# A change to a kernel

A Trainium2 kernel in raw Bass. Each change is traced through the code before it is run; then its result is given, and at the end why.

## The inputs

From the reference program:

~~~python
kernel_name = 'mk_xattn_seq_d2_seqx_r8_7dde93'
~~~

The reference program's inputs, by name, type and shape:

~~~text
x: float32 [32, 64, 256]
ctx_2048: float32 [32, 64, 256]
mask_1x1xSxS2_fc1: float32 [1, 1, 64, 64]
mask_Bx1xSxS2_ff1: float32 [32, 1, 64, 64]
L0_xattn_gamma: float32 [64]
L0_xattn_beta: float32 [64]
L0_xattn_Wq: float32 [512, 64]
L0_xattn_bq: float32 [512]
L0_xattn_Wkv: float32 [1024, 64]
L0_xattn_bkv: float32 [1024]
L0_xattn_Wo: float32 [64, 512]
L0_xattn_bo: float32 [64]
L1_xattn_ln1_s: float32 [256]
L1_xattn_ln1_b: float32 [256]
L1_xattn_w_qkv: float32 [256, 768]
L1_xattn_b_qkv: float32 [768]
L1_xattn_w_ao: float32 [256, 256]
L1_xattn_b_ao: float32 [256]
L1_xattn_ln2_s: float32 [256]
L1_xattn_ln2_b: float32 [256]
L1_xattn_w_q: float32 [256, 256]
L1_xattn_b_q: float32 [256]
L1_xattn_w_kv: float32 [256, 512]
L1_xattn_b_kv: float32 [512]
L1_xattn_w_co: float32 [256, 256]
L1_xattn_b_co: float32 [256]
L1_xattn_ln3_s: float32 [256]
L1_xattn_ln3_b: float32 [256]
L1_xattn_w1: float32 [256, 1024]
L1_xattn_b1: float32 [1024]
L1_xattn_w2: float32 [1024, 256]
L1_xattn_b2: float32 [256]
~~~

## The kernel

This version passes the check below. Parts that the changes do not touch are left out, as marked.

~~~python
from contextlib import ExitStack
import concourse.bass as bass
from concourse import mybir
F32 = mybir.dt.float32
F32R = mybir.dt.float32r
ALU = mybir.AluOpType
ACT = mybir.ActivationFunctionType
AX = mybir.AxisListType
P = 128
B, S, D = 32, 64, 256
NP = B // 2
H0, C0 = 8, 64
QT, KT = D // P, D // P
SCALE0 = float(C0) ** -0.5
# ... lines 15 to 17 left out
        self.idx, self.par, self.before = idx, par, before
# ... lines 19 to 41 left out
def layer0(nc, sb, psum, sem, block, x, ctx, gamma, beta, Wq, bq, Wkv, bkv, Wo, bo, x1, w_att):
    wq2 = sb("wq2", [C0, H0, 2, C0], F32)
    wk2 = sb("wk2", [C0, H0, 2, C0], F32)
    wv2 = sb("wv2", [C0, H0, 2, C0], F32)
    wo_nat = sb("wo_nat", [C0, H0 * C0], F32)
    wo2 = sb("wo2", [C0, H0, 2, C0], F32)
    bq_sb = sb("bq_sb", [C0, H0], F32)
    bv_sb = sb("bv_sb", [C0, H0], F32)
    gamma2 = sb("gamma2", [P, 1], F32)
    beta2 = sb("beta2", [P, 1], F32)
    bo2 = sb("bo2", [P, 1], F32)
    a_st = sb("a_st", [P, H0, P], F32R)
    qbias = sb("qbias", [P, H0], F32)
    wvo_hi = sb("wvo_hi", [P, H0 * C0], F32R)
    wvo_lo = sb("wvo_lo", [P, H0 * C0], F32R)
    obias = sb("obias", [P, 1], F32)
# ... lines 58 to 60 left out
    xd = sb("xd", [P, 2, 2, D], F32)
    cd = sb("cd", [P, 2, 2, D], F32)
    xp = sb("xp", [P, 2, D], F32)
    bnst = sb("bnst", [P, 2, 6], F32)
    mv = sb("mv", [P, 2, 2], F32)
    mvm = sb("mvm", [P, 2, 2], F32)
    dev = sb("dev", [P, 2], F32)
    dev2 = sb("dev2", [P, 2], F32)
    veps = sb("veps", [P, 2], F32)
    rstd = sb("rstd", [P, 2], F32)
    s1 = sb("s1", [P, 2], F32)
    ms1 = sb("ms1", [P, 2], F32)
    s2 = sb("s2", [P, 2], F32)
    xh = sb("xh", [P, 2, 2, D], F32R)
    xn = sb("xn", [P, 2, D], F32)
    xl = sb("xl", [P, 2, 2, D], F32R)
    cs = sb("cs", [P, 2, 2, D], F32R)
    c1 = sb("c1", [P, 2, 2, D], F32R)
    qh = sb("qh", [P, 2, H0, 2, D], F32R)
    ql = sb("ql", [P, 2, 2, H0, D], F32R)
    vw = sb("vw", [P, 2, 2, KT, H0, C0 + 1], F32)
    pt = sb("pt", [P, 2, KT, D], F32)
    nmax = sb("nmax", [P, 2, H0, QT], F32)
    nmaxt = sb("nmaxt", [H0 * QT, 2, P], F32R)
    rden = sb("rden", [P, 2, 2, QT], F32)
    yn = sb("yn", [P, 2, 4, 2, QT, C0], F32)
    ysum = sb("ysum", [P, 2, 4, QT, C0], F32)
    ot = sb("ot", [P, 2, QT, 2, C0], F32)
    T = [psum[:, 0], psum[:, 1]]
    M = [psum[:, 2], psum[:, 3]]
    J = [psum[:, 4], psum[:, 5]]
# ... lines 92 to 98 stand in the diff
    s_c = [sem("ctx_loaded0"), sem("ctx_loaded1")]
    s_xp = [sem("xres_loaded0"), sem("xres_loaded1")]
    s_bn, s_mv, s_st = sem("bn_done"), sem("row_stats"), sem("sample_stats")
    s_dev, s_dev2, s_veps = sem("dev_done"), sem("dev2_done"), sem("var_eps")
    s_aff, s_xh, s_xn, s_xl = sem("affine"), sem("x_high"), sem("x_norm"), sem("x_low")
    s_cs, s_c1, s_csl = sem("ctx_high"), sem("ctx_high_ones"), sem("ctx_low")
    s_q, s_qh, s_ql = sem("q_projected"), sem("q_high"), sem("q_low")
    s_s, s_max = sem("scores_for_max"), sem("max_taken")
    s_mt, s_mtc, s_row = sem("max_transposed"), sem("max_rounded"), [sem("max_row0"), sem("max_row1")]
    s_v, s_vw = sem("v_projected"), sem("v_copied")
    s_t, s_exp, s_pv = sem("scores"), sem("probs"), sem("weighted")
    s_rden, s_yn, s_ysum = sem("denominators"), sem("normalised"), sem("heads_summed")
    s_tick = sem("wait_carrier")
    s_ot, s_x1 = sem("out_transposed"), sem("x1_ready")
# ... lines 113 to 128 stand in the diff
                sp.dma_start(xd[half, p.par], x[bass.ds(p.idx * 2, 2)].rearrange("n c s -> c n s")
                             ).then_inc(s_x[p.par], 16)
            for copy in range(2):
                half = slice(64 * copy, 64 * copy + 64)
                sp.dma_start(cd[half, p.par], ctx[bass.ds(p.idx * 2, 2)].rearrange("n c s -> c n s")
                             ).then_inc(s_c[p.par], 16)
        def max_row(p, n):
            sp.wait_ge(s_mtc, p.idx * 2 + n + 1)
            sp.dma_start(ql[C0:C0 + 1, p.par, n].rearrange("a h (t q) -> a (h t) q", t=QT).bitcast(F32),
                         nmaxt[:, n].bitcast(F32)).then_inc(s_row[n], 16)
        def step(p):
            if exists(p, 0):
                max_row(p, 1)
                wait(sp, s_x1, p.idx - 1)
                sp.dma_start(xp[:, p.par], x[bass.ds(p.idx * 2, 2)].rearrange("n c s -> (n c) s")
                             ).then_inc(s_xp[p.par], 16)
            if exists(p, 3):
                p3 = p.next(3)
                wait(sp, s_xh, 2 * (p3.idx - 1))
                wait(sp, s_xl, p3.idx - 1)
                wait(sp, s_csl, p3.idx - 1)
                wait(sp, s_c1, p3.idx - 1)
                load(p3)
# ... lines 152 to 158 stand in the diff
    @block.gpsimd
    def _(pool):
        nc.gpsimd.memset(ident[:], 0.0).then_inc(s_const, 1)
        nc.gpsimd.memset(mean64[:], 1.0 / C0).then_inc(s_const, 1)
        nc.gpsimd.memset(neghalf[:], -0.5).then_inc(s_const, 1)
        nc.gpsimd.memset(vw[:, :, :, :, :, C0:C0 + 1], 1.0).then_inc(s_const, 1)
# ... lines 165 to 172 stand in the diff
            wait(pool, s_xn, 2 * p.idx)
            wait(pool, s_xl, p.idx)
            nc.gpsimd.tensor_tensor(rstd[:], veps[:], neghalf[:], ALU.pow).then_inc(s_aff, 1)
            pool.wait_ge(s_aff, 4 * p.idx + 1)
            nc.gpsimd.tensor_tensor(s1[:], rstd[:], gamma2[:].broadcast_to([P, 2]), ALU.mult).then_inc(s_aff, 1)
            pool.wait_ge(s_aff, 4 * p.idx + 2)
            nc.gpsimd.tensor_tensor(ms1[:], s1[:], mvm[:, :, 0], ALU.mult).then_inc(s_aff, 1)
            pool.wait_ge(s_aff, 4 * p.idx + 3)
            nc.gpsimd.tensor_tensor(s2[:], beta2[:].broadcast_to([P, 2]), ms1[:], ALU.subtract).then_inc(s_aff, 1)
            pool.wait_ge(s_aff, 4 * p.idx + 4)
            pool.sem_inc(s_tick, 1)
            for n in range(2):
                nc.gpsimd.tensor_scalar(xn[:, n], xd[:, p.par, n], s1[:, n:n + 1], s2[:, n:n + 1],
                                        ALU.mult, ALU.add).then_inc(s_xn, 1)
            pool.wait_ge(s_xn, 2 * p.idx + 2)
            pool.wait_ge(s_xh, 2 * p.idx + 2)
            wait(pool, s_q, H0 * (p.idx - 1))
            nc.gpsimd.tensor_tensor(xl[:, p.par], xn[:], xh[:, p.par].bitcast(F32), ALU.subtract).then_inc(s_xl, 1)
        def prepare_context(p):
            pool.wait_ge(s_xl, p.idx + 1)
            pool.wait_ge(s_cs, p.idx + 1)
            nc.gpsimd.tensor_tensor(cs[C0:P, p.par], cd[C0:P, p.par], cs[C0:P, p.par].bitcast(F32),
                                    ALU.subtract).then_inc(s_csl, 1)
        def sum_heads(p, n):
            pool.wait_ge(s_yn, 8 * p.idx + 4 * n + 4)
            c = 6 * p.idx + 3 * n
            yv = yn[:, n].rearrange("p a b t c -> p (a b) t c")
            a = ysum[:, n]
            wait(pool, s_ysum, c)
            nc.gpsimd.tensor_tensor(a, yv[:, 0:4], yv[:, 4:8], ALU.add).then_inc(s_ysum, 1)
            pool.wait_ge(s_ysum, c + 1)
            nc.gpsimd.tensor_tensor(a[:, 0:2], a[:, 0:2], a[:, 2:4], ALU.add).then_inc(s_ysum, 1)
            pool.wait_ge(s_ysum, c + 2)
            wait(pool, s_ot, p.idx - 1)
            nc.gpsimd.tensor_tensor(ot[:, p.par, :, n], a[:, 0], a[:, 1], ALU.add).then_inc(s_ysum, 1)
        def step(p):
            if exists(p, 1):
                prepare_context(p.next())
                pool.wait_ge(s_csl, p.idx + 2)
            if exists(p, -1):
                sum_heads(p.next(-1), 1)
            if exists(p, 0):
                sum_heads(p, 0)
            if exists(p, 2):
                prepare_x(p.next(2))
        step(Pair(-2, 0, -1))
        step(Pair(-1, 1, -1))
        run_steps(pool, step, 0, NP - 1, 2, NP - 3)
        sum_heads(Pair(NP - 1, (NP - 1) % 2, (NP - 1) // 2), 1)
    @block.scalar
    def _(act):
        act.wait_ge(s_fold, 1)
# ... lines 225 to 231 stand in the diff
            wait(act, s_q, H0 * (p.idx - 1))
            for n in range(2):
                nc.scalar.activation(xh[:, p.par, n], xd[:, p.par, n], ACT.Identity, bias=s2[:, n:n + 1],
                                     scale=s1[:, n:n + 1]).then_inc(s_xh, 1)
        def context_high(p):
            act.wait_ge(s_c[p.par], 32 * (p.before + 1))
            wait(act, s_v, 4 * (p.idx - 1))
            wait(act, s_s, 16 * (p.idx - 1))
            wait(act, s_t, 16 * (p.idx - 1))
            nc.scalar.copy(cs[:, p.par], cd[:, p.par]).then_inc(s_cs, 1)
        def context_ones(p):
            nc.scalar.copy(c1[0:C0, p.par], cd[0:C0, p.par]).then_inc(s_c1, 1)
        def q_high(p, h):
            act.wait_ge(s_q, H0 * p.idx + h + 1)
            if h == 0:
                wait(act, s_s, 16 * (p.idx - 1))
                wait(act, s_t, 16 * (p.idx - 1))
            nc.scalar.activation(qh[:, p.par, h].rearrange("p n s -> p (n s)"), J[h % 2], ACT.Identity,
                                 bias=qbias[:, h:h + 1]).then_inc(s_qh, 1)
        def v_copy(p, n, kt):
            act.wait_ge(s_v, 4 * p.idx + 2 * n + 2 - kt)
            if n == 0 and kt == 1:
                wait(act, s_pv, 16 * (p.idx - 1))
            nc.scalar.copy(vw[:, p.par, n, kt, :, 0:C0], J[kt].rearrange("p (h c) -> p h c", c=C0)
                           ).then_inc(s_vw, 1)
        def exp(p, u):
            act.wait_ge(s_t, 16 * p.idx + u + 1)
            wait(act, s_pv, 16 * p.idx + u - 1)
            nc.scalar.activation(pt[:, u % 2].rearrange("p t q -> p (t q)"), T[u % 2], ACT.Exp
                                 ).then_inc(s_exp, 1)
        def step(p):
            for u in range(16):
                if u < H0 and exists(p, 1):
                    q_high(p.next(), u)
                if exists(p, 0):
                    exp(p, u)
                if u == 0 and exists(p, 1):
                    context_high(p.next())
                if u == 1 and exists(p, 1):
                    context_ones(p.next())
                if u in (11, 12, 13, 14) and exists(p, 1):
                    v_copy(p.next(), (u - 11) // 2, 1 - (u - 11) % 2)
# ... lines 274 to 279 stand in the diff
    def _(dve):
# ... lines 281 to 297 stand in the diff
            for n in range(2):
                nc.vector.bn_stats(bnst[:, n], xd[:, p.par, n]).then_inc(s_bn, 1)
            dve.wait_ge(s_bn, 2 * p.idx + 2)
            wait(dve, s_st, 2 * p.idx)
            wait(dve, s_dev, 2 * p.idx)
            dve.sem_inc(s_tick, 1)
            for n in range(2):
                nc.vector.bn_aggr(mv[:, n], bnst[:, n]).then_inc(s_mv, 1)
        def deviation(p):
            dve.wait_ge(s_st, 2 * p.idx + 1)
            wait(dve, s_aff, 4 * p.idx)
            wait(dve, s_veps, p.idx)
            wait(dve, s_dev2, p.idx)
            nc.vector.tensor_copy(mvm[:], Y[0][:, STATS:STATS + 4].rearrange("p (n k) -> p n k", k=2)).then_inc(s_dev, 1)
            dve.wait_ge(s_dev, 2 * p.idx + 1)
            dve.wait_ge(s_mv, 2 * p.idx + 2)
            nc.vector.tensor_tensor(dev[:], mv[:, :, 0], mvm[:, :, 0], ALU.subtract).then_inc(s_dev, 1)
            dve.wait_ge(s_dev, 2 * p.idx + 2)
            nc.vector.tensor_tensor(dev2[:], dev[:], dev[:], ALU.mult).then_inc(s_dev2, 1)
        def variance(p):
            dve.wait_ge(s_st, 2 * p.idx + 2)
            nc.vector.scalar_tensor_tensor(veps[:], Y[0][:, STATS:STATS + 2], EPS, mvm[:, :, 1], ALU.add, ALU.add
                                           ).then_inc(s_veps, 1)
        def q_low(p, h):
            dve.wait_ge(s_qh, H0 * p.idx + h + 1)
            if h == 0:
                wait(dve, s_t, 16 * (p.idx - 1))
            nc.vector.scalar_tensor_tensor(ql[0:C0, p.par, :, h], J[h % 2][0:C0].rearrange("p (n s) -> p n s", n=2),
                                           qbias[0:C0, h:h + 1], qh[0:C0, p.par, h].bitcast(F32),
                                           ALU.add, ALU.subtract).then_inc(s_ql, 1)
        def maximum(p, k):
# ... lines 329 to 332 left out
            nc.vector.tensor_reduce(out=nmax[:, n, h], in_=M[k % 2].rearrange("p (t k) -> p t k", t=QT),
                                    op=ALU.max, axis=AX.X, negate=True).then_inc(s_max, 1)
        def round_max(p, n):
            dve.wait_ge(s_mt, 2 * p.idx + n + 1)
            wait(dve, s_row[n], 16 * p.idx)
            nc.vector.tensor_copy(nmaxt[:, n], J[0][0:H0 * QT, 0:P]).then_inc(s_mtc, 1)
        def normalise(p, g):
# ... lines 340 to 342 left out
            yb = Y[g % 2][:, 0:2 * QT * (C0 + 1)].rearrange("p (b t c) -> p b t c", t=QT, c=C0 + 1)
            nc.vector.reciprocal(rden[:, g % 2], yb[:, :, :, C0]).then_inc(s_rden, 1)
            dve.wait_ge(s_rden, 8 * p.idx + g + 1)
            if a == 0:
                wait(dve, s_ysum, 6 * (p.idx - 1) + 3 * n + 1)
            nc.vector.tensor_tensor(yn[:, n, a], yb[:, :, :, 0:C0], bc(rden[:, g % 2], 3, C0), ALU.mult
                                    ).then_inc(s_yn, 1)
        def residual(p):
            dve.wait_ge(s_ot, p.idx + 1)
            dve.wait_ge(s_xp[p.par], 16 * (p.before + 1))
            nc.vector.scalar_tensor_tensor(x1[:, p.idx], J[1][:, 0:D], obias[:], xp[:, p.par], ALU.add, ALU.add
                                           ).then_inc(s_x1, 1)
        def step(p):
            for u in range(16):
                if u == 1 and exists(p, 0):
                    round_max(p, 1)
                if u < H0 and exists(p, 1):
                    q_low(p.next(), u)
                if u == 0 and exists(p, -1):
                    normalise(p.next(-1), 7)
                if u == 9 and exists(p, -1):
                    residual(p.next(-1))
                if u == 12 and exists(p, 3):
                    row_stats(p.next(3))
                if u == 3 and exists(p, 2):
                    deviation(p.next(2))
                if u == 7 and exists(p, 2):
                    variance(p.next(2))
                if u % 2 == 1 and u > 1 and exists(p, 0):
                    normalise(p, u // 2 - 1)
                for k in MAX_UNITS[u]:
                    if exists(p, 1):
                        maximum(p.next(), k)
# ... lines 376 to 382 stand in the diff
        residual(Pair(NP - 1, (NP - 1) % 2, (NP - 1) // 2))
# ... lines 384 to 407 stand in the diff
                wait(pe, s_veps, p.idx)
                mm(Y[0][:, STATS:STATS + 4], mean64[:], mv[0:C0].rearrange("p n k -> p (n k)"), start=True, stop=True
                   ).then_inc(s_st, 1)
            else:
                pe.wait_ge(s_dev2, p.idx + 1)
                mm(Y[0][:, STATS:STATS + 2], mean64[:], dev2[0:C0], start=True, stop=True).then_inc(s_st, 1)
        def project_q(p, h):
            if h == 0:
                pe.wait_ge(s_xl, p.idx + 1)
                pe.wait_ge(s_xh, 2 * p.idx + 2)
                wait(pe, s_vw, 4 * p.idx)
            else:
                wait(pe, s_ql, H0 * p.idx + h - 1)
            if h == 2:
                wait(pe, s_mtc, 2 * p.idx)
            mm(J[h % 2], a_st[:, h], xh[:, p.par].rearrange("p n s -> p (n s)"), start=True, stop=False)
            mm(J[h % 2], a_st[:, h], xl[:, p.par].rearrange("p n s -> p (n s)"), start=False, stop=True
               ).then_inc(s_q, 1)
        def scores_for_max(p, k):
            n, h = k // H0, k % H0
            if k == 0:
                pe.wait_ge(s_csl, p.idx + 1)
            if n == 0:
                pe.wait_ge(s_qh, H0 * p.idx + h + 1)
            wait(pe, s_max, 16 * p.idx + k - 1)
            for qt in range(QT):
                last = mm(M[k % 2][:, qt * D:(qt + 1) * D], qh[:, p.par, h, n, qt * P:(qt + 1) * P], cs[:, p.par, n],
                          start=True, stop=True)
            last.then_inc(s_s, 1)
        def transpose_max(p, n):
            pe.wait_ge(s_max, 16 * p.idx + 8 * n + 8)
            nc.tensor.transpose(J[0][0:H0 * QT, 0:P], nmax[:, n].rearrange("p h t -> p (h t)"), ident[:]
                                ).then_inc(s_mt, 1)
        def project_v(p, n, kt):
# ... lines 442 to 448 left out
            keys = slice(kt * P, (kt + 1) * P)
            mm(J[kt], cs[:, p.par, n, keys], wvo_hi[:], start=True, stop=False)
            mm(J[kt], cs[:, p.par, n, keys], wvo_lo[:], start=False, stop=True).then_inc(s_v, 1)
        def scores(p, u):
# ... lines 453 to 459 left out
            for kt in range(KT):
                keys = slice(kt * P, (kt + 1) * P)
                out = T[u % 2][:, kt * D:(kt + 1) * D]
                mm(out, cs[:, p.par, n, keys], qh[:, p.par, h, n], start=True, stop=False)
                last = mm(out, c1[:, p.par, n, keys], ql[:, p.par, n, h], start=False, stop=True)
            last.then_inc(s_t, 1)
        def weigh(p, u):
# ... lines 467 to 473 left out
            for qt in range(QT):
                at = (u % 2 * QT + qt) * (C0 + 1)
                out = Y[u // 2 % 2][:, at:at + C0 + 1]
                for kt in range(KT):
                    last = mm(out, pt[:, u % 2, kt, qt * P:(qt + 1) * P], vw[:, p.par, n, kt, h],
                              start=(kt == 0), stop=(kt == KT - 1))
            last.then_inc(s_pv, 1)
        def transpose_out(p):
            pe.wait_ge(s_ysum, 6 * p.idx + 6)
            for qt in range(QT):
                last = nc.tensor.transpose(J[1][:, qt * P:(qt + 1) * P],
                                           ot[:, p.par, qt].rearrange("q n c -> q (n c)"), ident[:])
            last.then_inc(s_ot, 1)
        def step(p):
            for u in range(16):
                if u < H0 and exists(p, 1):
                    project_q(p.next(), u)
                if u == 0 and exists(p, -1):
                    weigh(p.next(-1), 15)
                if u == 1 and exists(p, 0):
                    if exists(p, 1):
                        pe.wait_ge(s_ql, H0 * (p.idx + 1) + 1)
                    pe.wait_ge(s_vw, 4 * (p.idx + 1))
                    transpose_max(p, 1)
                if u == 2 and exists(p, 2):
                    stats(p.next(2), 0)
                if u == 6 and exists(p, 2):
                    stats(p.next(2), 1)
                if u == 9 and exists(p, -1):
                    pe.wait_ge(s_ql, H0 * (p.idx + 2 if exists(p, 1) else NP))
                    pe.wait_ge(s_vw, 4 * (p.idx + 1))
                    transpose_out(p.next(-1))
                if exists(p, 0):
                    scores(p, u)
                    if u > 0:
                        weigh(p, u - 1)
                for k in MAX_UNITS[u]:
                    if exists(p, 1):
                        scores_for_max(p.next(), k)
                if u == 11 and exists(p, 1):
                    pe.wait_ge(s_ql, H0 * (p.idx + 2))
                    transpose_max(p.next(), 0)
# ... lines 516 to 521 stand in the diff
        pe.wait_ge(s_x1, NP - 1)
        transpose_out(Pair(NP - 1, (NP - 1) % 2, (NP - 1) // 2))
    return s_x1
NH, HD = 16, D // 16
G = D // P
FF = 4 * D
SCALE1 = float(HD) ** -0.5
TOK = 2 * S
class Attention:
    def __init__(self, name, sb, sem, cross):
        cols = 2 * D if cross else D
        self.cross = cross
        self.bnst = sb(name + "_bnst", [P, 6], F32)
        self.mv = sb(name + "_mv", [P, 2], F32)
        self.veps = sb(name + "_veps", [P, 1], F32)
        self.rstd = sb(name + "_rstd", [P, 1], F32)
        self.xc = sb(name + "_xc", [P, D], F32)
        self.hh = sb(name + "_hh", [P, cols], F32R)
        self.hl = sb(name + "_hl", [P, cols], F32R)
        self.qs = sb(name + "_qs", [P, G, TOK], F32)
        self.q8 = sb(name + "_q8", [P, G, 2, 8, S], F32)
        self.kT = sb(name + "_kT", [P, G, TOK], F32)
        self.vz = sb(name + "_vz", [P, 2, 2, D], F32)
        self.t = sb(name + "_t", [P, 2, 8, S], F32)
        self.nmax = sb(name + "_nmax", [P, 2, 8], F32)
        self.den = sb(name + "_den", [P, 2, 8], F32)
        self.rden = sb(name + "_rden", [P, 2, 8], F32)
        self.pT = sb(name + "_pT", [P, 8, P], F32)
        self.yh = sb(name + "_yh", [P, G, TOK], F32R)
        self.yl = sb(name + "_yl", [P, G, TOK], F32R)
        self.xb = sb(name + "_xb", [P, D], F32)
# ... lines 553 to 558 left out
class AttentionWeights:
# ... lines 560 to 581 left out
    def load(self, sp):
        for dst, src in self.loads:
            sp.dma_start(dst, src, allow_slow_non_contiguous=True).then_inc(self.loaded, 16)
class MlpWeights:
# ... lines 586 to 607 left out
    def load(self, sp):
        for dst, src in self.loads:
            sp.dma_start(dst, src, allow_slow_non_contiguous=True).then_inc(self.loaded, 16)
def split_high(nc, raw, hi, scale):
    if scale is None:
        return nc.scalar.copy(hi, raw)
    return nc.scalar.activation(hi, raw, ACT.Copy, scale=scale)
def split_low(nc, raw, hi, lo, scale):
    if scale is None:
        return nc.vector.tensor_tensor(lo, raw, hi.bitcast(F32), ALU.subtract)
    return nc.vector.scalar_tensor_tensor(lo, raw, scale, hi.bitcast(F32), ALU.mult, ALU.subtract)
def layer1_attentions(nc, sb, psum, sem, block, ctx, cross_mask, w, w_mlp, x1):
# ... lines 620 to 640 left out
    QK, V, T = psum[:, 4], psum[:, 5], psum[:, 6]
    YO = psum[:, 7]
    s_const, s_hi, s_lo = sem("const1_set"), sem("w1_high"), sem("w1_low")
# ... lines 644 to 646 left out
    def in_steps(eng, half, after):
        def step(i):
            half(SELF, f2=at(i, 0), b1=at(i, -1), f1=at(i, -2), sm=at(i, -3), b2=at(i, -4))
            half(CROSS, f2=at(i, -2), b1=at(i, -3), f1=at(i, 1), sm=at(i, 0), b2=at(i, -1))
# ... lines 651 to 668 left out
    def _(sp):
        def load(p):
            wait(sp, CROSS.done["transposed"], p)
            sp.dma_start(ctok[:], ctx[bass.ds(p * 2, 2)].rearrange("n t f -> (n t) f")).then_inc(s_ctx, 16)
            wait(sp, CROSS.done["masked"], 2 * p)
            wait(sp, s_ma, p)
            for h2 in range(2):
                sp.dma_start(m_cross[S * h2:S * h2 + S],
                             cross_mask[bass.ds(p * 2, 2), 0].rearrange("n q k -> q n k")).then_inc(s_cm, 16)
        load(0)
        w_mlp.load(sp)
        load(1)
        with sp.Fori(2, NP) as p:
            load(p)
    @block.gpsimd
    def _(pool):
        nc.gpsimd.memset(ident[:], 0.0).then_inc(s_const, 1)
        nc.gpsimd.memset(mask8[:], 1.0).then_inc(s_const, 1)
        nc.gpsimd.memset(neghalf[:], -0.5).then_inc(s_const, 1)
        pool.wait_ge(s_const, 3)
        nc.gpsimd.affine_select(out=ident[:], in_=ident[:], compare_op=ALU.not_equal, fill=1.0, base=0,
                                pattern=[[-1, P]], channel_multiplier=1).then_inc(s_const, 1)
        nc.gpsimd.affine_select(out=mask8[:], in_=mask8[:], compare_op=ALU.is_ge, fill=0.0, base=0,
                                pattern=[[-HD, 8]], channel_multiplier=1).then_inc(s_const, 1)
        pool.wait_ge(s_const, 5)
        nc.gpsimd.affine_select(out=mask8[:], in_=mask8[:], compare_op=ALU.is_ge, fill=0.0, base=HD - 1,
                                pattern=[[HD, 8]], channel_multiplier=-1).then_inc(s_const, 1)
        pool.wait_ge(w.loaded, 16 * len(w.loads))
        nc.gpsimd.tensor_scalar(ma_self[:], m_self[:], 1e4, -1e4, ALU.mult, ALU.add).then_inc(s_const, 1)
        def after(i):
            if i == -1:
                for a in (SELF, CROSS):
                    nc.gpsimd.memset(a.vz[:], 0.0).then_inc(s_vz0, 1)
                pool.wait_ge(s_const, 7)
        def half(a, f2, b1, f1, sm, b2):
            done, o = a.done, other(a)
            if sm is not None:
                for n in range(2):
# ... lines 707 to 710 left out
                    nc.gpsimd.tensor_tensor(o.t[:, n], o.t[:, n], bc(term, 1, 8), ALU.add
# ... lines 712 to 716 left out
            if f2 is not None:
                pool.wait_ge(done["qs"], 2 * f2 + 2)
                wait(pool, done["s"], 2 * f2)
                for n in range(2):
                    q_n = bc(a.qs[:, 1, S * n:S * n + S], 1, 8)
                    nc.gpsimd.tensor_tensor(a.q8[:, 1, n], q_n, bc(mask8[:], 2, S), ALU.mult).then_inc(done["q8_g1"], 1)
                if a.cross:
# ... lines 724 to 726 left out
                    nc.gpsimd.tensor_scalar(ma_cross[:], m_cross[:], 1e4, -1e4, ALU.mult, ALU.add).then_inc(s_ma, 1)
            if b1 is not None:
# ... lines 729 to 731 left out
                nc.gpsimd.tensor_tensor(a.xb[:], x1[:, b1], bias_out[:, 1 if a.cross else 0], ALU.add
                                        ).then_inc(done["xb"], 1)
        in_steps(pool, half, after)
    @block.scalar
    def _(act):
        def split(first, last):
            for raw, hi, _, scale in pieces[first:last]:
                split_high(nc, raw, hi, scale).then_inc(s_hi, 1)
        act.wait_ge(w.loaded, 16 * len(w.loads))
        split(0, 2)
        def after(i):
# ... lines 743 to 750 left out
            if NP <= i < NP + 4:
                raw, hi, _, scale = w_mlp.pieces[i - NP]
                split_high(nc, raw, hi, scale).then_inc(w_mlp.high, 1)
        def half(a, f2, b1, f1, sm, b2):
# ... lines 755 to 769 left out
            if b1 is not None:
                for n in range(2):
# ... lines 772 to 774 left out
                    nc.scalar.copy(a.pT[:, 4 * n:4 * n + 4].rearrange("p a q -> p (a q)"), PB[:, n]).then_inc(done["pT"], 1)
# ... lines 776 to 782 left out
            if f1 is not None:
                act.wait_ge(o.done["transposed"], f1 + 1)
                wait(act, o.done["v"], f1)
                nc.scalar.copy(o.hh[:], T[:, 0:o.hh.shape[1]]).then_inc(o.done["hh"], 1)
# ... lines 787 to 793 left out
            if f2 is not None:
                act.wait_ge(done["v"], f2 + 1)
                wait(act, done["y"], f2)
                for n in range(2):
                    for hp2 in range(2):
                        src = V[S * n:S * n + S, 0:D].rearrange("k (gj a h d) -> k gj a h d", a=2, h=2, d=HD)[:, :, hp2]
                        dst = a.vz[S * hp2:S * hp2 + S, n].rearrange("k h (gj a c d) -> k gj a c h d", a=2, c=2, d=HD)
                        for h2 in range(2):
                            nc.scalar.copy(dst[:, :, hp2, h2, h2], src[:, :, h2]).then_inc(done["vz"], 1)
        in_steps(act, half, after)
    @block.vector
    def _(dve):
        def split(first, last):
            for n in range(first, last):
                raw, hi, lo, scale = pieces[n]
                dve.wait_ge(s_hi, n + 1)
                split_low(nc, raw, hi, lo, scale).then_inc(s_lo, 1)
        dve.wait_ge(w.loaded, 16 * len(w.loads))
        dve.wait_ge(s_const, 7)
        def after(i):
            if i == -1:
                split(0, 3)
                dve.wait_ge(s_b, 1)
                nc.vector.tensor_tensor(bias1[:], V[:, 0:3 * G], bias1[:], ALU.add).then_inc(s_bf, 1)
                nc.vector.tensor_tensor(bias2[:, 0:G], V[:, 16:16 + G], bias2[:, 0:G], ALU.add).then_inc(s_bf, 1)
                dve.wait_ge(s_bf, 2)
                nc.vector.tensor_scalar(bias1[:, 0:G], bias1[:, 0:G], SCALE1, None, ALU.mult).then_inc(s_bf, 1)
                nc.vector.tensor_scalar(bias2[:, 0:G], bias2[:, 0:G], SCALE1, None, ALU.mult).then_inc(s_bf, 1)
# ... lines 822 to 824 left out
            if NP <= i < NP + 4:
                raw, hi, lo, scale = w_mlp.pieces[i - NP]
                dve.wait_ge(w_mlp.high, i - NP + 1)
                split_low(nc, raw, hi, lo, scale).then_inc(w_mlp.low, 1)
        def half(a, f2, b1, f1, sm, b2):
            done, o, bias = a.done, other(a), (bias2 if a.cross else bias1)
            odone = o.done
            if f1 is not None:
# ... lines 833 to 843 left out
                nc.vector.tensor_scalar(o.veps[:], o.mv[:, 1:2], EPS, None, ALU.add).then_inc(odone["veps"], 1)
            if sm is not None:
                for n in range(2):
# ... lines 847 to 852 left out
                    if n == 0:
                        dve.wait_ge(odone["nmax"], 2 * sm + 1)
                        nc.vector.tensor_tensor(o.t[:, 0], o.t[:, 0], bc(o.nmax[:, 0], 2, S), ALU.add
                                                ).then_inc(odone["shifted"], 1)
            if f1 is not None:
                dve.wait_ge(odone["rstd"], f1 + 1)
                wait(dve, odone["transposed"], f1)
                nc.vector.tensor_scalar(o.xc[:], x1[:, f1], o.mv[:, 0:1], o.rstd[:], ALU.subtract, ALU.mult
                                        ).then_inc(odone["xc"], 1)
            if f2 is not None:
                dve.wait_ge(done["qs"], 2 * f2 + 1)
                wait(dve, done["s"], 2 * f2)
                for n in range(2):
                    q_n = bc(a.qs[:, 0, S * n:S * n + S], 1, 8)
                    nc.vector.tensor_tensor(a.q8[:, 0, n], q_n, bc(mask8[:], 2, S), ALU.mult).then_inc(done["q8_g0"], 1)
            if b2 is not None:
                dve.wait_ge(odone["o"], b2 + 1)
                dve.wait_ge(odone["xb"], b2 + 1)
                nc.vector.tensor_tensor(x1[:, b2], YO[:, D:2 * D], o.xb[:], ALU.add).then_inc(odone["x"], 1)
            if sm is not None:
                dve.wait_ge(odone["exp"], 2 * sm + 1)
                wait(dve, odone["rden"], 2 * sm)
                nc.vector.tensor_reduce(out=o.den[:, 0], in_=o.t[:, 0], op=ALU.add, axis=AX.X).then_inc(odone["den"], 1)
                dve.wait_ge(odone["den"], sm + 1)
                for n in range(2):
# ... lines 878 to 881 left out
                    nc.vector.tensor_tensor(o.t[:, n], o.t[:, n], bc(o.rden[:, n], 2, S), ALU.mult
                                            ).then_inc(odone["probs"], 1)
            if f1 is not None:
                dve.wait_ge(odone["hh"], f1 + 1)
                wait(dve, odone["v"], f1)
                nc.vector.tensor_tensor(o.hl[:], T[:, 0:o.hl.shape[1]], o.hh[:].bitcast(F32), ALU.subtract
                                        ).then_inc(odone["hl"], 1)
            if b1 is not None:
                for g in range(G):
                    dve.wait_ge(done["yh"], 2 * b1 + 2)
                    wait(dve, done["o"], b1)
                    nc.vector.scalar_tensor_tensor(a.yl[:, g], YO[:, g * TOK:(g + 1) * TOK],
                                                   bias[:, 2 * G + g:2 * G + g + 1], a.yh[:, g].bitcast(F32),
                                                   ALU.add, ALU.subtract).then_inc(done["yl"], 1)
            if f2 is not None:
                wait(dve, done["p_transposed"], 2 * f2)
                for n in range(2):
# ... lines 899 to 902 left out
                    nc.vector.tensor_tensor(a.t[:, n], SB[:, n].rearrange("p (h k) -> p h k", k=S), bc(mask, 1, 8),
                                            ALU.mult).then_inc(done["masked"], 1)
        in_steps(dve, half, after)
    @block.tensor
    def _(pe):
        mm = nc.tensor.matmul
        pe.wait_ge(w.loaded, 16 * len(w.loads))
        pe.wait_ge(s_const, 7)
        def after(i):
            if i == -1:
                for at_col, raw, n, blocks in ((0, w.qkv, 0, 3 * G), (16, w.cq, 1, G)):
                    for m in range(blocks):
                        for kt in range(G):
                            last = mm(V[:, at_col + m:at_col + m + 1], raw[:, kt, m * P:(m + 1) * P],
# ... lines 917 to 922 left out
            if i == NP + 1:
                pe.wait_ge(w_mlp.loaded, 16 * len(w_mlp.loads))
                pe.wait_ge(CROSS.done["hl"], NP)
                for m in range(FF // P):
                    for kt in range(G):
                        last = mm(w_mlp.product[:, m:m + 1], w_mlp.w1_raw[:, kt, m * P:(m + 1) * P],
                                  w_mlp.lnb[:, kt:kt + 1], start=(kt == 0), stop=(kt == G - 1))
                last.then_inc(w_mlp.multiplied, 1)
        def three(out, pairs):
            n = len(pairs)
            for k, ((lh, ll), (rh, rl)) in enumerate(pairs):
                mm(out, lh, rh, start=(k == 0), stop=False)
                mm(out, ll, rh, start=False, stop=False)
                last = mm(out, lh, rl, start=False, stop=(k == n - 1))
            return last
        def half(a, f2, b1, f1, sm, b2):
            done, o = a.done, other(a)
            if f2 is not None:
# ... lines 941 to 943 left out
                for m in range(2 * G):
                    pairs = []
                    for kt in range(G):
                        src = D if a.cross and m >= G else 0
                        cols = slice(src + kt * TOK, src + (kt + 1) * TOK)
# ... lines 949 to 957 left out
            if b2 is not None:
                pe.wait_ge(o.done["yl"], 2 * b2 + 2)
                hi, lo = (wco_hi, wco_lo) if o.cross else (wao_hi, wao_lo)
                pairs = [((o.yh[:, g], o.yl[:, g]), (hi[:, g], lo[:, g])) for g in range(G)]
# ... lines 962 to 971 left out
            if f2 is not None:
# ... lines 973 to 975 left out
                for kt in range(G):
                    src = D if a.cross else 0
                    cols = slice(src + kt * TOK, src + (kt + 1) * TOK)
# ... lines 979 to 982 left out
            if f1 is not None:
                wait(pe, done["hl"], before(o, f1))
                wait(pe, o.done["hl"], f1)
                if o.cross:
                    pe.wait_ge(s_ctx, 16 * (f1 + 1))
                    for kt in range(G):
                        nc.tensor.transpose(T[:, D + kt * TOK:D + (kt + 1) * TOK], ctok[:, kt * P:(kt + 1) * P], ident[:])
                pe.wait_ge(o.done["xc"], f1 + 1)
                for kt in range(G):
                    last = nc.tensor.transpose(T[:, kt * TOK:(kt + 1) * TOK], o.xc[:, kt * P:(kt + 1) * P], ident[:])
                last.then_inc(o.done["transposed"], 1)
            if b1 is not None:
# ... lines 995 to 998 left out
                for n in range(2):
                    for g in range(G):
                        for jj in range(2):
                            for h2 in range(2):
                                at_f = g * P + jj * S
                                last = mm(YO[S * jj:S * jj + S, g * TOK + n * S:g * TOK + (n + 1) * S],
# ... lines 1005 to 1007 left out
            if f2 is not None:
# ... lines 1009 to 1011 left out
                for g in range(G):
                    for n in range(2):
                        pe.wait_ge(done["q8_g1" if g else "q8_g0"], 2 * f2 + n + 1)
                        for r in range(4):
                            hp = 4 * g + r
                            last = mm(SB[:, n, hp * S:(hp + 1) * S],
# ... lines 1018 to 1021 left out
        in_steps(pe, half, after)
def layer1_mlp(nc, sb, psum, sem, block, w, x1, out):
    NG, GT = NP // 2, 2 * TOK
    M = FF // P
# ... lines 1026 to 1036 left out
    gf = sb("mlp_gelu", [P, M, GT], F32)
    gh = sb("mlp_gelu_high", [P, 2, M, GT], F32R)
    gl = sb("mlp_gelu_low", [P, 2, M, GT], F32R)
    res = sb("mlp_result", [P, 2, 2, D], F32)
    H = psum[:, 0:4]
    T, O = psum[:, 4], psum[:, 5]
    s_const, s_bf = sem("const2_set"), sem("bias1_folded")
# ... lines 1044 to 1051 left out
    def _(sp):
        def step(q):
            if exists(q, 0, NG):
                sp.wait_ge(s_res, q.idx + 1)
                sp.dma_start(out[bass.ds(q.idx * 4, 4)].rearrange("(i n) c s -> (n c) i s", n=2), res[:, q.par]
                             ).then_inc(s_out[q.par], 16)
        run_steps(sp, step, 0, NG - 1, 2, 5)
        for par in range(2):
            sp.wait_ge(s_out[par], 16 * NG // 2)
    @block.gpsimd
    def _(pool):
        nc.gpsimd.memset(ident[:], 0.0).then_inc(s_const, 1)
        nc.gpsimd.memset(neghalf[:], -0.5).then_inc(s_const, 1)
        pool.wait_ge(s_const, 2)
        nc.gpsimd.affine_select(out=ident[:], in_=ident[:], compare_op=ALU.not_equal, fill=1.0, base=0,
                                pattern=[[-1, P]], channel_multiplier=1).then_inc(s_const, 1)
        pool.wait_ge(s_const, 3)
        pool.wait_ge(w.loaded, 16 * len(w.loads))
        def step(q):
# ... lines 1071 to 1075 left out
            if exists(q, 0, NG):
                wait(pool, s_res, q.idx)
                nc.gpsimd.tensor_tensor(xb[:], x1[:, bass.ds(q.idx * 2, 2)], bc(bias2[:], 1, 2), ALU.add).then_inc(s_xb, 1)
# ... lines 1079 to 1082 left out
    def _(act):
        act.wait_ge(s_bf, 1)
        def step(q):
            if exists(q, 1, NG):
                n = q.next()
                for m in range(M):
# ... lines 1089 to 1094 left out
                    if m % 2 == 1:
                        act.wait_ge(s_g, 8 * n.idx + m + 1)
                        wait(act, s_o, 2 * (n.idx - 1))
                        nc.scalar.copy(gh[:, n.par, m - 1:m + 1], gf[:, m - 1:m + 1]).then_inc(s_gh, 1)
            if exists(q, 2, NG):
# ... lines 1100 to 1102 left out
                nc.scalar.copy(hh[:].rearrange("p k t -> p (k t)"), T).then_inc(s_hh, 1)
# ... lines 1104 to 1107 left out
    def _(dve):
        dve.wait_ge(w.multiplied, 1)
        nc.vector.tensor_tensor(bias1[:], w.product, bias1[:], ALU.add).then_inc(s_bf, 1)
        def norm(n):
# ... lines 1112 to 1122 left out
            nc.vector.tensor_scalar(veps[:], mv[:, :, 1], EPS, None, ALU.add).then_inc(s_veps, 1)
        def step(q):
            if exists(q, 2, NG):
                norm(q.next(2))
            if exists(q, 1, NG):
                n = q.next()
                for k in range(4):
                    dve.wait_ge(s_gh, 4 * n.idx + k + 1)
                    wait(dve, s_o, 2 * (n.idx - 1))
                    nc.vector.tensor_tensor(gl[:, n.par, 2 * k:2 * k + 2], gf[:, 2 * k:2 * k + 2],
                                            gh[:, n.par, 2 * k:2 * k + 2].bitcast(F32), ALU.subtract).then_inc(s_gl, 1)
# ... lines 1134 to 1137 left out
            if exists(q, 2, NG):
# ... lines 1139 to 1141 left out
                nc.vector.tensor_tensor(hl[:].rearrange("p k t -> p (k t)"), T,
                                        hh[:].rearrange("p k t -> p (k t)").bitcast(F32), ALU.subtract).then_inc(s_hl, 1)
            if exists(q, 0, NG):
# ... lines 1145 to 1147 left out
                nc.vector.tensor_tensor(res[:, q.par].rearrange("p i s -> p (i s)"), O,
                                        xb[:].rearrange("p i s -> p (i s)"), ALU.add).then_inc(s_res, 1)
        def centre(n):
            dve.wait_ge(s_rstd, n.idx + 1)
            wait(dve, s_t, n.idx)
            for k in range(2):
                nc.vector.tensor_scalar(xc[:, k], x1[:, n.idx * 2 + k], mv[:, k, 0:1], rstd[:, k:k + 1], ALU.subtract,
                                        ALU.mult).then_inc(s_xc, 1)
# ... lines 1156 to 1159 left out
    def _(pe):
        mm = nc.tensor.matmul
        pe.wait_ge(s_const, 3)
        pe.wait_ge(w.low, len(w.pieces))
        def step(q):
            if exists(q, 1, NG):
                n = q.next()
                pe.wait_ge(s_hl, n.idx + 1)
                for m in range(M):
# ... lines 1169 to 1171 left out
                    for kt in range(G):
                        hi, lo = w1_hi[:, kt, m * P:(m + 1) * P], w1_lo[:, kt, m * P:(m + 1) * P]
                        mm(o, hi, hh[:, kt], start=(kt == 0), stop=False)
                        mm(o, lo, hh[:, kt], start=False, stop=False)
                        last = mm(o, hi, hl[:, kt], start=False, stop=(kt == G - 1))
                    if m % 2 == 1:
                        last.then_inc(s_h, 1)
            if exists(q, 2, NG):
# ... lines 1180 to 1182 left out
                for k in range(2):
                    for kt in range(G):
                        last = nc.tensor.transpose(T[:, kt * GT + k * TOK:kt * GT + (k + 1) * TOK],
                                                   xc[:, k, kt * P:(kt + 1) * P], ident[:])
                last.then_inc(s_t, 1)
            if exists(q, 0, NG):
                pe.wait_ge(s_gl, 4 * q.idx + 4)
                wait(pe, s_res, q.idx)
                for k in range(2):
                    o = O[:, k * D:(k + 1) * D]
                    tok = slice(k * TOK, (k + 1) * TOK)
                    for m in range(M):
                        mm(o, gh[:, q.par, m, tok], w2_hi[:, m], start=(m == 0), stop=False)
                        mm(o, gh[:, q.par, m, tok], w2_lo[:, m], start=False, stop=False)
                        last = mm(o, gl[:, q.par, m, tok], w2_hi[:, m], start=False, stop=(m == M - 1))
# ... lines 1198 to 1213 left out
                def sem(name):
                    return enter(stack, nc.semaphore, name)
# ... lines 1216 to 1247 left out
~~~

## The check

Each version is built for the chip and then run in the instruction-level simulator with its race detector on. The run must end, and the outputs must be finite and agree with the reference within bounds. A version can fail by a data race, a semaphore race, a deadlock, NaN or inf, wrong values, a read of memory that it has not written, or a refusal by the build. The simulator fills memory that was never written with NaN and refuses most reads of bytes that still belong to an earlier tile. The race detector takes semaphore waits and drains, with what follows from them, as order. Queue order serves between TensorE's matmuls and transposes, except in the row-tile case below; on another engine it does not order a compute instruction's write after an earlier compute instruction's read, whatever the distance. It also counts as data races, when nothing orders them, two engines on one PSUM bank and 32-partition quadrant, reads included; two matmuls from different row tiles of one tiling mode into one bank and quadrant; and two Pool instructions in which different Q7 cores both read or both write the same 16 partitions, the cores being counted from each operand's start partition. A wait on an engine's compute instruction covers its earlier compute instructions. Most reads of SBUF or PSUM bytes last written under another tensor's name are refused, padding included.

## Change 1, to the kernel above

~~~diff
--- before.py
+++ after.py
@@ -92,7 +92,7 @@
     Y = [psum[:, 6], psum[:, 7]]
     STATS = 2 * QT * (C0 + 1)
     MAX_UNITS = [[], [], [0], [1], [2], [3], [4], [5], [6], [7, 8], [9], [10], [11], [12], [13], [14, 15]]
-    s_w, s_const, s_ones = sem("w_loaded"), sem("const_set"), sem("ones_set")
+    s_wqk, s_w, s_const, s_ones = sem("wq_wk_loaded"), sem("w_loaded"), sem("const_set"), sem("ones_set")
     s_wot, s_wot_ev = sem("wo_transposed"), sem("wo_copied")
     s_fold, s_fold_ev, s_fold_lo = sem("folded"), sem("fold_high"), sem("fold_low")
     s_x = [sem("x_loaded0"), sem("x_loaded1")]
@@ -113,16 +113,9 @@
     @block.sync
     def _(sp):
         for copy in range(2):
-            sp.dma_start(wq2[:, :, copy], Wq.rearrange("(h o) c -> o h c", o=C0)).then_inc(s_w, 16)
-            sp.dma_start(wk2[:, :, copy], Wkv[0:H0 * C0].rearrange("(h o) c -> o h c", o=C0)).then_inc(s_w, 16)
-            sp.dma_start(wv2[:, :, copy], Wkv[H0 * C0:].rearrange("(h o) c -> o h c", o=C0)).then_inc(s_w, 16)
-            half = slice(64 * copy, 64 * copy + 64)
-            sp.dma_start(gamma2[half], gamma.rearrange("(c a) -> c a", a=1)).then_inc(s_w, 16)
-            sp.dma_start(beta2[half], beta.rearrange("(c a) -> c a", a=1)).then_inc(s_w, 16)
-            sp.dma_start(bo2[half], bo.rearrange("(c a) -> c a", a=1)).then_inc(s_w, 16)
-        sp.dma_start(wo_nat[:], Wo).then_inc(s_w, 16)
-        sp.dma_start(bq_sb[:], bq.rearrange("(h o) -> o h", o=C0), allow_slow_non_contiguous=True).then_inc(s_w, 16)
-        sp.dma_start(bv_sb[:], bkv[H0 * C0:].rearrange("(h o) -> o h", o=C0), allow_slow_non_contiguous=True).then_inc(s_w, 16)
+            sp.dma_start(wq2[:, :, copy], Wq.rearrange("(h o) c -> o h c", o=C0)).then_inc(s_wqk, 16)
+            sp.dma_start(wk2[:, :, copy], Wkv[0:H0 * C0].rearrange("(h o) c -> o h c", o=C0)).then_inc(s_wqk, 16)
+        sp.dma_start(bq_sb[:], bq.rearrange("(h o) -> o h", o=C0), allow_slow_non_contiguous=True).then_inc(s_wqk, 16)
         def load(p):
             for copy in range(2):
                 half = slice(64 * copy, 64 * copy + 64)
@@ -152,7 +145,16 @@
             if exists(p, 1):
                 max_row(p.next(), 0)
         load(Pair(0, 0, 0))
+        sp.dma_start(wo_nat[:], Wo).then_inc(s_w, 16)
+        for copy in range(2):
+            sp.dma_start(wv2[:, :, copy], Wkv[H0 * C0:].rearrange("(h o) c -> o h c", o=C0)).then_inc(s_w, 16)
+            half = slice(64 * copy, 64 * copy + 64)
+            sp.dma_start(gamma2[half], gamma.rearrange("(c a) -> c a", a=1)).then_inc(s_w, 16)
+            sp.dma_start(beta2[half], beta.rearrange("(c a) -> c a", a=1)).then_inc(s_w, 16)
+            sp.dma_start(bo2[half], bo.rearrange("(c a) -> c a", a=1)).then_inc(s_w, 16)
+        sp.dma_start(bv_sb[:], bkv[H0 * C0:].rearrange("(h o) -> o h", o=C0), allow_slow_non_contiguous=True).then_inc(s_w, 16)
         load(Pair(1, 1, 0))
+        sp.wait_ge(s_ones, 4)
         w_att.load(sp)
         step(Pair(-1, 1, -1))
         run_steps(sp, step, 0, NP - 1, 2, NP - 5)
@@ -165,8 +167,10 @@
         pool.wait_ge(s_const, 1)
         nc.gpsimd.affine_select(out=ident[:], in_=ident[:], compare_op=ALU.not_equal, fill=1.0, base=0,
                                 pattern=[[-1, P]], channel_multiplier=1).then_inc(s_const, 1)
-        pool.wait_ge(s_w, 16 * 15)
         pool.wait_ge(s_const, 5)
+        nc.gpsimd.memset(ql[C0:P, 0].bitcast(F32), 0.0).then_inc(s_ones, 1)
+        pool.wait_ge(s_ones, 4)
+        pool.wait_ge(s_w, 16 * 10)
         def prepare_x(p):
             pool.wait_ge(s_veps, p.idx + 1)
             wait(pool, s_xh, 2 * p.idx)
@@ -225,7 +229,6 @@
         for b in range(2):
             nc.scalar.activation(a_st[:, 4 * b:4 * b + 4], T[b].rearrange("p (h c) -> p h c", c=P), ACT.Copy,
                                  scale=SCALE0).then_inc(s_fold_ev, 1)
-        nc.scalar.copy(wvo_hi[:], M[0]).then_inc(s_fold_ev, 1)
         nc.scalar.activation(qbias[:], M[1][:, 0:H0], ACT.Copy, scale=SCALE0).then_inc(s_fold_ev, 1)
         def prepare_x(p):
             act.wait_ge(s_aff, 4 * p.idx + 4)
@@ -274,6 +277,8 @@
                 if u == 11 and exists(p, 2):
                     prepare_x(p.next(2))
         step(Pair(-2, 0, -1))
+        act.wait_ge(s_fold, 2)
+        nc.scalar.copy(wvo_hi[:], M[0]).then_inc(s_fold_ev, 1)
         step(Pair(-1, 1, -1))
         run_steps(act, step, 0, NP - 1, 2, NP - 3)
     @block.vector
@@ -281,17 +286,7 @@
         nc.vector.memset(c1[C0:P].bitcast(F32), 0.0).then_inc(s_ones, 1)
         dve.wait_ge(s_ones, 1)
         nc.vector.memset(c1[C0:C0 + 1].bitcast(F32), 1.0).then_inc(s_ones, 1)
-        nc.vector.memset(ql[C0:P].bitcast(F32), 0.0).then_inc(s_ones, 1)
-        dve.wait_ge(s_wot, 1)
-        for copy in range(2):
-            nc.vector.tensor_copy(wo2[:, :, copy], J[0][0:C0].rearrange("o (h c) -> o h c", c=C0)).then_inc(s_wot_ev, 1)
-        dve.wait_ge(s_fold_ev, 4)
-        for b in range(2):
-            hi = a_st[C0:P, 4 * b:4 * b + 4]
-            nc.vector.scalar_tensor_tensor(hi, T[b][C0:P].rearrange("p (h c) -> p h c", c=P), SCALE0,
-                                           hi.bitcast(F32), ALU.mult, ALU.subtract).then_inc(s_fold_lo, 1)
-        nc.vector.tensor_tensor(wvo_lo[:], M[0], wvo_hi[:].bitcast(F32), ALU.subtract).then_inc(s_fold_lo, 1)
-        nc.vector.tensor_tensor(obias[:], M[1][:, 32:33], bo2[:], ALU.add).then_inc(s_fold_lo, 1)
+        nc.vector.memset(ql[C0:P, 1].bitcast(F32), 0.0).then_inc(s_ones, 1)
         def row_stats(p):
             dve.wait_ge(s_x[p.par], 32 * (p.before + 1))
             wait(dve, s_mv, 2 * p.idx)
@@ -376,7 +371,18 @@
                 if u == 11 and exists(p, 1):
                     round_max(p.next(), 0)
         row_stats(Pair(0, 0, 0))
+        dve.wait_ge(s_fold_ev, 3)
+        for b in range(2):
+            hi = a_st[C0:P, 4 * b:4 * b + 4]
+            nc.vector.scalar_tensor_tensor(hi, T[b][C0:P].rearrange("p (h c) -> p h c", c=P), SCALE0,
+                                           hi.bitcast(F32), ALU.mult, ALU.subtract).then_inc(s_fold_lo, 1)
+        dve.wait_ge(s_wot, 1)
+        for copy in range(2):
+            nc.vector.tensor_copy(wo2[:, :, copy], J[0][0:C0].rearrange("o (h c) -> o h c", c=C0)).then_inc(s_wot_ev, 1)
         step(Pair(-2, 0, -1))
+        dve.wait_ge(s_fold_ev, 4)
+        nc.vector.tensor_tensor(wvo_lo[:], M[0], wvo_hi[:].bitcast(F32), ALU.subtract).then_inc(s_fold_lo, 1)
+        nc.vector.tensor_tensor(obias[:], Y[1][:, 0:1], bo2[:], ALU.add).then_inc(s_fold_lo, 1)
         step(Pair(-1, 1, -1))
         run_steps(dve, step, 0, NP - 1, 2, NP - 5)
         normalise(Pair(NP - 1, (NP - 1) % 2, (NP - 1) // 2), 7)
@@ -384,24 +390,17 @@
     @block.tensor
     def _(pe):
         mm = nc.tensor.matmul
-        pe.wait_ge(s_w, 16 * 15)
+        pe.wait_ge(s_wqk, 16 * 5)
+        for h in range(H0):
+            mm(T[h // 4][:, h % 4 * P:(h % 4 + 1) * P], wq2[:, h].rearrange("o a c -> o (a c)"),
+               wk2[:, h].rearrange("o a c -> o (a c)"), start=True, stop=True)
+            last = mm(M[1][:, h:h + 1], wk2[:, h].rearrange("o a c -> o (a c)"), bq_sb[:, h:h + 1], start=True, stop=True)
+        last.then_inc(s_fold, 1)
+        pe.wait_ge(s_w, 16 * 10)
         pe.wait_ge(s_const, 5)
         for h in range(H0):
             last = nc.tensor.transpose(J[0][0:C0, h * C0:(h + 1) * C0], wo_nat[:, h * C0:(h + 1) * C0], ident[0:C0, 0:C0])
         last.then_inc(s_wot, 1)
-        for h in range(H0):
-            mm(T[h // 4][:, h % 4 * P:(h % 4 + 1) * P], wq2[:, h].rearrange("o a c -> o (a c)"),
-               wk2[:, h].rearrange("o a c -> o (a c)"), start=True, stop=True)
-            mm(M[1][:, h:h + 1], wk2[:, h].rearrange("o a c -> o (a c)"), bq_sb[:, h:h + 1], start=True, stop=True)
-        pe.wait_ge(s_wot_ev, 2)
-        for h in range(H0):
-            mm(M[0][:, h * C0:(h + 1) * C0], wv2[:, h].rearrange("o a c -> o (a c)"), wo2[:, h, 0], start=True, stop=True)
-        for h in range(H0):
-            last = mm(M[1][:, 32:33], wo2[:, h].rearrange("o a c -> o (a c)"), bv_sb[:, h:h + 1],
-                      start=(h == 0), stop=(h == H0 - 1))
-        last.then_inc(s_fold, 1)
-        pe.wait_ge(s_fold_lo, 4)
-        pe.wait_ge(s_ones, 3)
         def stats(p, k):
             if k == 0:
                 pe.wait_ge(s_mv, 2 * p.idx + 2)
@@ -516,6 +515,15 @@
                 if u in (11, 12, 13, 14) and exists(p, 1):
                     project_v(p.next(), (u - 11) // 2, 1 - (u - 11) % 2)
         step(Pair(-2, 0, -1))
+        pe.wait_ge(s_wot_ev, 2)
+        for h in range(H0):
+            mm(M[0][:, h * C0:(h + 1) * C0], wv2[:, h].rearrange("o a c -> o (a c)"), wo2[:, h, 0], start=True, stop=True)
+        for h in range(H0):
+            last = mm(Y[1][:, 0:1], wo2[:, h].rearrange("o a c -> o (a c)"), bv_sb[:, h:h + 1],
+                      start=(h == 0), stop=(h == H0 - 1))
+        last.then_inc(s_fold, 1)
+        pe.wait_ge(s_fold_lo, 4)
+        pe.wait_ge(s_ones, 4)
         step(Pair(-1, 1, -1))
         run_steps(pe, step, 0, NP - 1, 2, NP - 3)
         weigh(Pair(NP - 1, (NP - 1) % 2, (NP - 1) // 2), 15)
~~~

### Trace

1. The hunks in order.
 - Semaphores: `s_wqk` is added beside `s_w`, `s_const`, `s_ones`.
 - SP head: only wq2, wk2 (two copies each) and bq_sb load first, on `s_wqk`.
 - SP tail: wo_nat, wv2, gamma2, beta2, bo2, bv_sb load after `load(Pair(0, 0, 0))` on `s_w`; `sp.wait_ge(s_ones, 4)` is added.
 - Pool: it gains the memset of `ql[C0:P, 0]` with an increment of `s_ones`, then waits for `s_ones` 4 and `s_w` 160.
 - ACT: the copy to wvo_hi moves after `step(Pair(-2, 0, -1))`, behind `s_fold` 2.
 - DVE head: the ql memset shrinks to parity 1; fold work leaves.
 - DVE tail: fold work goes after `row_stats(Pair(0, 0, 0))` and after step -2; obias now reads Y[1].
 - PE head: the q/k fold runs first on `s_wqk`, then the wo transposes.
 - PE tail: the v/o fold into M[0] and Y[1][:, 0:1] follows step -2, with waits `s_fold_lo` 4 and `s_ones` 4.

2. DMA counts. `s_wqk`: 2 copies × (wq2, wk2) = 4, plus bq_sb = 5, so 80; PE waits `16 * 5`. `s_w`: wo_nat 1, 2 × (wv2, gamma2, beta2, bo2) = 8, bv_sb 1, so 10 and 160; Pool and PE wait `16 * 10`. Both waits ask for the whole total, so no partial fill from DMAs in flight can meet them early.

3. Are the moved weight reads covered? PE reads wq2, wk2, bq_sb after 80. It reads wo_nat, wv2, bv_sb after `pe.wait_ge(s_w, 16 * 10)`. Pool reads gamma2 and beta2 in `prepare_x` after its own wait. DVE reads bo2 after `s_fold_ev` 4, which ACT reaches only past `s_fold` 2, which PE raises only past `s_w`. The chain covers bo2.

4. The fold chain. PE increments `s_fold` on the last M[1] matmul, covering the T[0], T[1] and M[1] writes. ACT makes two a_st evacuations and qbias: `s_fold_ev` = 3. DVE waits 3, reads T[0] and T[1], and makes `s_fold_lo` 2. So ACT and DVE do not touch the T banks together. The transposes go to J[0], bank 4, apart from banks 0, 1 and 3 that ACT reads. DVE takes J[0] after `s_wot` 1 and makes `s_wot_ev` 2.

5. Could the new positions deadlock? DVE copies wo2 before its step -2, so PE's `pe.wait_ge(s_wot_ev, 2)` after step -2 can be met. In step -2, PE runs only `stats(p.next(2), k)` for pair 0, which depends on DVE's row_stats(0) and deviation(0). DVE's fold work before that step needs `s_fold_ev` 3 and `s_wot` 1, both raised by work ahead of PE's step. ACT's step -2 runs prepare_x(0), needing `s_aff` 4 from Pool, which needs `s_veps` 1 from DVE's step -2. After it, ACT needs `s_fold` 2 from PE, whose remaining needs are met. `s_fold_ev` 4 then frees DVE for wvo_lo and obias, `s_fold_lo` reaches 2 + 1 + 1 = 4, and PE proceeds. No cycle.

6. PSUM at the tail. obias accumulates in bank 7 while stats uses bank 6, so the `start=(h == 0)` clear leaves the statistics alone. ACT reads M[0] after `s_fold` 2, and DVE reads it after `s_fold_ev` 4, in turn. PE overwrites M[0] or Y[1] only past `s_fold_lo` 4. That wait closes bank reuse.

7. ql initialisation. Pool writes partitions 64 to 127 of parity 0, DVE those of parity 1: disjoint bytes. SP's max_row writes row C0 of ql after `s_ones` 4; PE reads c1 and ql after `s_ones` 4. The total is DVE 3 + Pool 1 = 4, so these waits name every increment and close. Pool's own wait for 4 needs only DVE's three head memsets, which depend on nothing from Pool unless the next step says otherwise.

8. The remaining waits on `s_ones`. DVE's head reads: `nc.vector.memset(c1[C0:P].bitcast(F32), 0.0).then_inc(s_ones, 1)`, then `dve.wait_ge(s_ones, 1)`, then `memset(c1[C0:C0 + 1]...1.0)`. Is the value 1 still DVE's own? Before, all three increments came from DVE, and the first was its c1 zero fill. Now Pool has `nc.gpsimd.memset(ql[C0:P, 0].bitcast(F32), 0.0).then_inc(s_ones, 1)`. What stands before it is `pool.wait_ge(s_const, 5)`. `s_const` is raised in the printed lines by Pool's four memsets and its affine_select, none of which waits for DVE.

9. Two schedules by hand. If DVE's zero fill ends first, `s_ones` goes 0 to 1 from DVE and the wait means what it should. If Pool reaches its ql memset first, `s_ones` goes 0 to 1 from Pool; DVE's wait passes with the zero fill of c1 partitions 64 to 127 still in flight, and row 64 is written with 1.0 over it. Pool's removed `s_w` wait used to precede any later Pool work, but the new memset sits ahead of the replacement wait. No line orders Pool's increment after DVE's wait, so either increment can meet it. The engines run independently and synchronise only through semaphores, as the Trainium skill states in its architecture overview, so relative timing gives no order.

10. Consequence. The wait for 1 on a semaphore raised by two unordered engines is a semaphore race by the check's definition, even when timing favours DVE and the values come out right. A data race on c1 row 64 follows from it, since the wait was its sole ordering.

11. Remaining places. Pool's memset is F32 in SBUF, legal for that engine. Its affine_select finished before it through `s_const` 5, and the two touch different tensors. x and context loads keep their own semaphores.

12. Weighing. Counts, bank handovers and the fold chain close. The fault is at the kernel's start: `dve.wait_ge(s_ones, 1)` can now be met by Pool's increment. It holds on every schedule as a missing order, while the c1 overwrite needs an unlucky one. The forecast is a semaphore race, with a data race on c1 as the lesser alternative.

Verdict before the run: it fails with a semaphore race (chance of passing: 8 in 100).

### Result

The version failed with a semaphore race.

~~~text
SemaphoreRace: DVE (I-1236) waits for semaphore $104 ones_set >= 1, which can be met by DVE (I-1234) (incremented it to 1) and also by Pool (I-252) (incremented it to 2): on hardware the wait may pass after either.
~~~

## Trying a fix

Steps 8 and 9 found it: the wait I-1236 on `ones_set` ($104) for 1 belongs to DVE, whose zero fill I-1234 raised it to 1; Pool's ql memset I-252, which raised it to 2, is unordered with that wait. Pool must increment only after DVE's three.

~~~diff
--- before.py
+++ after.py
@@ -169,4 +169,5 @@
                                 pattern=[[-1, P]], channel_multiplier=1).then_inc(s_const, 1)
         pool.wait_ge(s_const, 5)
+        pool.wait_ge(s_ones, 3)
         nc.gpsimd.memset(ql[C0:P, 0].bitcast(F32), 0.0).then_inc(s_ones, 1)
         pool.wait_ge(s_ones, 4)
~~~

DVE's second and third increments follow its wait for 1, so Pool's wait for 3 places the fourth increment after that wait. Pool's own memset cannot count towards the 3. DVE's head memsets wait for nothing from Pool, so no cycle arises, and the total of 4 stays. The remaining risk is a second fault hidden in the moved fold work, though its printed counts and bank handovers close. Chance of passing: 88 in 100.

The patched version passed the check.

The pass confirms that placing Pool's increment behind DVE's three closes the semaphore race; the patched version was not run on a chip. The patch cures the fault with more order than needed. "Pool must increment only after DVE's three" is false: after the first, the increment that the wait counts, is enough. Given up beyond need is the overlap of Pool's ql memset with DVE's second and third head memsets, which a wait for 1 would have kept.

## Why change 1 failed

The check names a semaphore race without defining it; the message gives the rule, that a wait may not be one that either of two increments from different, unordered producers can meet. An increment that the wait does not count is safe when it is ordered after the wait, or after the increments that the wait counted. Before the change all three `s_ones` increments came from DVE, so 1 could mean only the zero fill.

On a chip the wait could pass early. The two c1 memsets stay on one engine, whose queue the Trainium skill's PSUM page describes as strict FIFO. Whether c1 would be damaged is unclear (not run).

The trace in hindsight. Steps 8 and 9 decided it, and both hold. Step 10's "by the check's definition" has no printed definition behind it: the check only names a semaphore race, and the message states the rule. Step 10's "A data race on c1 row 64 follows from it" is unproven by the run: the message reports only the semaphore race, and no run showed a c1 race. The patched version keeps the DMA counts, fold chain and bank handovers of steps 2 to 6 unchanged, so those doubts close for the simulator. No deciding step rested on left-out lines.

To carry over. When work moves to another engine and keeps its semaphore, check every intermediate wait on that semaphore, not only the waits for the new total: an unordered new producer can meet a wait meant for one particular increment.
